# A change to a kernel

A Trainium2 kernel in Tile for eight cores. Each change is traced through the code before it is run; then its result is given, and at the end why.

## The inputs

From the reference program:

~~~python
kernel_name = 'mk_flamingo_gated_d1_seqx_r2_a8a510'
~~~

The reference program's inputs, by name, type and shape, before any split over the cores:

~~~text
x: bfloat16 [2, 2048, 512]
ctx_1024: bfloat16 [2, 154, 512]
g_xattn: bfloat16 [1]
g_ffn: bfloat16 [1]
L0_ffn_gate_w: bfloat16 [8, 512]
L0_ffn_expert_w: bfloat16 [8, 512, 512]
~~~

## The kernel

This version passes the check below.

~~~python
import contextlib
import numpy as np
import ml_dtypes
import concourse.bass as bass
from concourse import mybir
A = mybir.AluOpType
AF = mybir.ActivationFunctionType
AX = mybir.AxisListType
F32 = mybir.dt.float32
BF = mybir.dt.bfloat16
BIG = 1e30
R, T, C = 154, 2048, 512
NCH, W = 32, 64
S = R + NCH - 1
NU = 9
NG, FL = 14, 14
GF0 = [round(g * (S - FL) / (NG - 1)) for g in range(NG)]
RP = 160
EPS = 1e-5
PERM = np.concatenate([np.r_[0:39], np.r_[115:154], np.r_[39:115]])
def input_shard_spec():
    return {"x": ("core_a", None, None), "ctx_1024": ("core_a", None, None)}
def constants():
    k = {}
    k["ident"] = np.eye(128, dtype=np.float32)
    sel = np.zeros((4, 128, 2, NG, 128), np.float32)
    rowi = np.zeros((4, 128, FL), np.float32)
    for q in range(4):
        for g in range(NG):
            for u in range(NU):
                c = 8 * q + u - 1
                m = NU * g + u
                if c < 0:
                    rowi[q, m, :] = -1.0
                    continue
                sel[q, 64 + c, 0, g, m] = 1.0
                sel[q, 32 + (NCH - 1 - c), 1, g, m] = 1.0
                rowi[q, m, :] = GF0[g] + np.arange(FL) - c
    k["sel"] = sel.reshape(4, 128, 2 * NG * 128)
    k["rowi"] = rowi
    kill = np.zeros((64, 1), np.float32)
    kill[[0, 32], 0] = BIG
    k["kill"] = kill
    ones = np.zeros((24, 78), np.float32)
    ones[[3, 7, 11], :] = 1.0
    k["onesel"] = ones
    k["iota"] = np.broadcast_to(np.r_[PERM, -1, -1].astype(np.float32), (128, R + 2)).copy()
    s16 = np.zeros((16, 128), np.float32)
    sr = np.zeros((78, 10, 128), np.float32)
    for e in range(8):
        s16[e, 16 * e:16 * e + 16] = 1.0
        for m in range(10):
            for i in range(16):
                r = 16 * (m % 5) + i
                if r < (78, 76)[m // 5]:
                    sr[r, m, 16 * e + i] = 1.0
    k["sel16"] = s16
    k["selr"] = sr.reshape(78, 1280)
    return k
def kernel(tc, ins, outs):
    nc = tc.nc
    K = constants()
    bfc = lambda a: a.astype(ml_dtypes.bfloat16)
    d_ident = nc.inline_tensor(K["ident"], name="c_ident")
    d_sel = nc.inline_tensor(K["sel"], name="c_sel")
    d_rowi = nc.inline_tensor(K["rowi"], name="c_rowi")
    d_kill = nc.inline_tensor(K["kill"], name="c_kill")
    d_ones = nc.inline_tensor(bfc(K["onesel"]), name="c_ones")
    d_identb = nc.inline_tensor(bfc(K["ident"]), name="c_identb")
    d_iota = nc.inline_tensor(K["iota"], name="c_iota")
    es = contextlib.ExitStack()
    order = contextlib.ExitStack()
    order.enter_context(tc.manual_schedule())
    with es:
        P = es.enter_context(tc.sbuf_pool(name="main", bufs=1))
        pT = es.enter_context(tc.psum_pool(name="pT", bufs=2))
        pD = es.enter_context(tc.psum_pool(name="pD", bufs=3))
        early = contextlib.ExitStack()
        pE = early.enter_context(tc.psum_pool(name="pE", bufs=2))
        E0 = early.enter_context(tc.sbuf_pool(name="early", bufs=1))
        wave = contextlib.ExitStack()
        WV = wave.enter_context(tc.sbuf_pool(name="wave", bufs=1, side="right"))
        late = contextlib.ExitStack()
        L0 = late.enter_context(tc.sbuf_pool(name="late", bufs=1, side="right"))
        x = ins["x"][0]
        ctx = ins["ctx_1024"][0]
        pid = nc.sync.partition_id()
        q = pid % 4
        ORDER = (0, 3, 1, 2)
        xn, xT = {}, {}
        xv = x.rearrange("(n t p) c -> n p t c", p=128, t=4)
        def load_nat(n):
            xn[n] = E0.tile([128, 4, C], BF, name=f"xn{n}")
            for z in range(2):
                nc.sync.dma_start(out=xn[n][:, 2 * z:2 * z + 2, :], in_=xv[n][:, 2 * z:2 * z + 2, :])
        junk = P.tile([128, 512], BF, name="junk")
        nc.vector.memset(junk[:], 0.0)
        identb = P.tile([128, 128], BF, name="identb")
        nc.scalar.dma_start(out=identb[:], in_=d_identb[:])
        cx = [P.tile([78, C], BF, name="cx0"), P.tile([76, C], BF, name="cx1")]
        nc.scalar.dma_start(out=cx[0][0:39, :], in_=ctx[0:39, :])
        nc.scalar.dma_start(out=cx[0][39:78, :], in_=ctx[115:154, :])
        kill = P.tile([64, 1], F32, name="kill")
        nc.scalar.dma_start(out=kill[:], in_=d_kill[:])
        ident = P.tile([128, 128], F32, name="ident")
        ones24 = P.tile([24, 78], BF, name="ones24")
        nc.scalar.dma_start(out=ones24[:], in_=d_ones[:])
        load_nat(0)
        load_nat(3)
        nc.sync.dma_start(out=cx[1][:], in_=ctx[39:115, :])
        nc.sync.dma_start(out=ident[:], in_=d_ident[:])
        load_nat(1)
        load_nat(2)
        for n in (1, 2):
            xT[n] = E0.tile([128, 4, 512], BF, name=f"xT{n}")
            for k in range(4):
                nc.sync.dma_start_transpose(xT[n][:, k, :], x[n * 512:(n + 1) * 512, k * 128:(k + 1) * 128])
        xq = P.tile([128, 4, C], BF, name="xq")
        gw = P.tile([8, C], BF, name="gw")
        def load_q():
            nc.sync.dma_start(out=xq[:], in_=x.rearrange("(q b p) c -> q p b c", q=4, p=128)[bass.ds(q, 1)].rearrange("o p b c -> (o p) b c"))
            nc.sync.dma_start(out=gw[:], in_=ins["L0_ffn_gate_w"][:])
        wv = ins["L0_ffn_expert_w"].rearrange("(z e) d c -> z (e d) c", z=2)
        WTs = [L0.tile([128, 4, 2048], BF, name=f"WT{z}") for z in range(2)]
        wparts = iter([(z, k) for z in range(2) for k in range(4)])
        def load_w():
            z, k = next(wparts)
            nc.sync.dma_start_transpose(WTs[z][:, k, :], wv[z, :, k * 128:(k + 1) * 128])
        warm = P.tile([1, 1], F32, name="warm")
        nc.scalar.activation(warm[:], junk[0:1, 0:1], AF.Sqrt)
        pj = pE.tile([128, 512], F32, name="pj", bufs=1)
        def spin(n, to=None):
            for _ in range(n):
                nc.tensor.matmul((to or pj)[:], junk[:, 0:128], junk[:], start=True, stop=True)
        def transpose_x(n, t, eng):
            if n not in xT:
                xT[n] = E0.tile([128, 4, 512], BF, name=f"xT{n}")
            pt = pE.tile([128, 4, 128], BF, name="ptx")
            for k in range(4):
                nc.tensor.transpose(pt[:, k, :], xn[n][:, t, k * 128:(k + 1) * 128], identb[:])
            eng(xT[n][:, :, t * 128:(t + 1) * 128], pt[:])
            if n == 0 or t < 2:
                spin(1)
        dD = nc.dram_tensor("dD", [2, 4, 170, 512], F32)
        dDv = dD[:].rearrange("h n r c -> (h n) r c")
        big = E0.tile([8, 512], F32, name="big")
        nc.gpsimd.memset(big[:], BIG)
        for r0 in (0, 162):
            nc.gpsimd.dma_start(out=dDv[:, r0:r0 + 8, :].rearrange("a r c -> r a c"),
                                in_=big[:].unsqueeze(1).to_broadcast([8, 8, 512]))
        g2 = P.tile([128, 2], BF, name="g2")
        nc.gpsimd.dma_start(out=g2[:, 0:1], in_=ins["g_xattn"][:].unsqueeze(0).to_broadcast([128, 1]))
        nc.gpsimd.dma_start(out=g2[:, 1:2], in_=ins["g_ffn"][:].unsqueeze(0).to_broadcast([128, 1]))
        DR = WV.tile([128, S + 1, W + 1], F32, name="DR")
        Dk, rt = DR[0:64], DR[64:128]
        NB = 4
        mt = [P.tile([64, W + 1], F32, name=f"mt{i}") for i in range(NB)]
        nc.gpsimd.memset(Dk[:, 0:24, :], BIG)
        nc.gpsimd.memset(Dk[:, 161:S + 1, :], BIG)
        nc.gpsimd.tensor_copy(Dk[:, 0:S, 0:1], kill[:].unsqueeze(2).to_broadcast([64, S, 1]))
        nc.gpsimd.memset(mt[0][:], BIG)
        nc.gpsimd.memset(mt[0][0:1, 1:2], 0.0)
        nc.gpsimd.memset(mt[0][32:33, 1:2], 0.0)
        nc.gpsimd.memset(rt[:, 0, :], BIG)
        ctxTa = P.tile([128, 4, R + 1], BF, name="ctxTa")
        nc.gpsimd.memset(ctxTa[:, :, R:R + 1], 1.0)
        ctxTd = P.tile([128, 4, R], BF, name="ctxTd")
        augA = P.tile([24, R], BF, name="augA")
        augD = P.tile([24, R], BF, name="augD")
        cvs = {}
        def context_sums(b, nr, c0):
            Qc = E0.tile([78, 4], F32, name=f"Qc{b}")
            sq = E0.tile([78, C], BF, name="sq", bufs=2)
            nc.vector.memset(Qc[:], 0.0)
            nc.vector.memset(Qc[:, 1:2], 1.0)
            nc.scalar.activation(sq[0:nr, :], cx[b][:], AF.Square, accum_out=Qc[0:nr, 0:1])
            nc.scalar.activation(sq[0:nr, :], cx[b][:], AF.Copy, accum_out=Qc[0:nr, 2:3])
            cv = E0.tile([78, 24], BF, name=f"cv{b}")
            r1 = E0.tile([78, 4], F32, name=f"r1{b}")
            r2 = E0.tile([78, 4], F32, name=f"r2{b}")
            nc.gpsimd.tensor_copy(cv[:, 0:4], Qc[:])
            nc.gpsimd.tensor_tensor(r1[:], Qc[:], cv[:, 0:4], A.subtract)
            nc.gpsimd.tensor_copy(cv[:, 4:8], cv[:, 0:4])
            nc.gpsimd.tensor_copy(cv[:, 12:16], r1[:])
            nc.gpsimd.tensor_copy(cv[:, 8:12], cv[:, 0:4])
            nc.gpsimd.tensor_tensor(r2[:], r1[:], cv[:, 12:16], A.subtract)
            nc.gpsimd.tensor_copy(cv[:, 16:20], cv[:, 12:16])
            nc.gpsimd.tensor_copy(cv[:, 20:24], r2[:])
            cvs[b] = cv
        def context_t(b, nr, c0):
            pt = pT.tile([128, 4, 128], BF, name="pt", tag="t")
            for k in range(4):
                nc.tensor.transpose(pt[:, k, 0:nr], cx[b][:, k * 128:(k + 1) * 128], identb[0:nr, 0:nr])
            nc.scalar.copy(ctxTa[:, :, c0:c0 + nr], pt[:, :, 0:nr])
            nc.scalar.copy(ctxTd[:, :, c0:c0 + nr], pt[:, :, 0:nr][:, :, ::-1])
        def context_a(b, nr, c0):
            pa = pT.tile([24, 128], BF, name="pa", tag="t")
            nc.tensor.transpose(pa[:, 0:nr], cvs[b][0:nr, :], identb[0:nr, 0:nr])
            nc.scalar.copy(augA[:, c0:c0 + nr], pa[:, 0:nr])
            nc.scalar.copy(augD[:, c0:c0 + nr], pa[:, 0:nr][:, ::-1])
        BL = ((0, 78, 0), (1, 76, 78))
        taug, R2 = {}, {}
        def bn(st, ns, lo, hi):
            for i in range(lo, hi):
                nc.vector.bn_stats(st[:, i, :], xn[ns[i // 4]][:, i % 4, :])
        def act_bn(st, ns, tiles):
            k = len(tiles)
            sm = E0.tile([128, k, 2], F32, name="sm")
            for j, i in enumerate(tiles):
                for v, f in enumerate((AF.Copy, AF.Square)):
                    junk2 = E0.tile([128, C], BF, name="junk2", bufs=2)
                    nc.scalar.activation(junk2[:], xn[ns[i // 4]][:, i % 4, :], f, accum_out=sm[:, j, v:v + 1])
            t = tiles[0]
            sl = st[:, t:t + k, :]
            nc.gpsimd.tensor_scalar(sl[:, :, 1], sm[:, :, 0], 1.0 / C, None, A.mult)
            sq2 = E0.tile([128, k], F32, name="sq2")
            nc.gpsimd.memset(sl[:, :, 5], 0.0)
            nc.gpsimd.tensor_tensor(sq2[:], sl[:, :, 1], sm[:, :, 0], A.mult)
            nc.gpsimd.tensor_copy(sl[:, :, 4], sl[:, :, 1])
            nc.gpsimd.tensor_tensor(sl[:, :, 2], sm[:, :, 1], sq2[:], A.subtract)
        def stats(st, ns, between=None):
            Q = E0.tile([128, 8, 4], F32, name="Q", bufs=2)
            w = [E0.tile([128, 8], F32, name=f"w{i}", bufs=2) for i in range(5)]
            me, mo = st[:, :, 1], st[:, :, 4]
            nc.vector.tensor_tensor(w[1][:], me, mo, A.subtract)
            nc.vector.tensor_tensor(w[2][:], st[:, :, 2], st[:, :, 5], A.add)
            nc.vector.tensor_tensor(w[0][:], me, mo, A.add)
            nc.vector.scalar_tensor_tensor(w[1][:], w[1][:], 0.25, w[1][:], A.mult, A.mult)
            nc.vector.tensor_scalar(w[2][:], w[2][:], 1.0 / C, EPS, A.mult, A.add)
            nc.vector.tensor_scalar(Q[:, :, 2], w[0][:], -0.5, None, A.mult)
            nc.vector.tensor_tensor(w[2][:], w[2][:], w[1][:], A.add)
            nc.scalar.activation(w[4][:], w[2][:], AF.Sqrt)
            if between:
                between()
            nc.vector.tensor_scalar(w[1][:], w[2][:], -EPS, -256.0, A.add, A.mult)
            nc.vector.reciprocal(w[3][:], w[4][:])
            nc.vector.tensor_scalar(Q[:, :, 0], w[4][:], -0.5, None, A.mult)
            nc.vector.tensor_scalar(Q[:, :, 3], w[3][:], -2.0, None, A.mult)
            nc.vector.tensor_tensor(Q[:, :, 1], w[1][:], w[3][:], A.mult)
            V = E0.tile([128, 8, 24], BF, name="V", bufs=2)
            e1 = E0.tile([128, 8, 4], F32, name="e1", bufs=2)
            nc.vector.tensor_copy(V[:, :, 0:4], Q[:])
            nc.vector.tensor_tensor(e1[:], Q[:], V[:, :, 0:4], A.subtract)
            nc.vector.tensor_copy(V[:, :, 4:8], e1[:])
            nc.vector.tensor_tensor(V[:, :, 8:12], e1[:], V[:, :, 4:8], A.subtract)
            nc.vector.tensor_copy(V[:, :, 12:20], V[:, :, 0:8])
            nc.vector.tensor_copy(V[:, :, 20:24], V[:, :, 0:4])
            return Q, V
        def scale_rows(n):
            pr = pT.tile([78, 512], F32, name="pr", tag="t")
            nc.tensor.matmul(pr[:], ones24[:], taug[n][:], start=True, stop=True)
            return pr
        def keep_scale(n, pr):
            R2[n] = E0.tile([78, 512], F32, name=f"R2{n}")
            nc.scalar.copy(R2[n][:], pr[:])
        def rows_of(V, ns):
            for i, n in enumerate(ns):
                pv = pE.tile([24, 512], BF, name="pv", tag="ptx")
                for t in range(4):
                    nc.tensor.transpose(pv[:, t * 128:(t + 1) * 128], V[:, 4 * i + t, :], identb[:])
                taug[n] = E0.tile([24, 512], BF, name=f"taug{n}")
                (nc.vector.tensor_copy if n in (3, 1) else nc.scalar.copy)(taug[n][:], pv[:])
        def dots(b, h, n):
            _, nr, c0 = BL[b]
            cT = ctxTd if h == 0 else ctxTa
            m = n if h == 0 else 3 - n
            rv = (lambda ap: ap) if h == 0 else (lambda ap: ap[:, ::-1])
            pd = pD.tile([78, 512], F32, name="pd", tag="d")
            for k in range(4):
                nc.tensor.matmul(pd[0:nr, :], cT[:, k, c0:c0 + nr], rv(xT[m][:, k, :]), start=(k == 0), stop=False)
            return pd
        def dist(jobs, vec, pds=None):
            def front(i):
                b, h, n = jobs[i]
                _, nr, c0 = BL[b]
                au = augD if h == 0 else augA
                m = n if h == 0 else 3 - n
                rv = (lambda ap: ap) if h == 0 else (lambda ap: ap[:, ::-1])
                pd = pds[i] if pds else dots(b, h, n)
                if vec:
                    keep_scale(m, scale_rows(m))
                nc.tensor.matmul(pd[0:nr, :], au[:, c0:c0 + nr], rv(taug[m][:]), start=False, stop=True)
                dq = E0.tile([78, 512], F32, name="dq", bufs=3)
                if vec:
                    nc.vector.scalar_tensor_tensor(dq[0:nr, :], pd[0:nr, :], 0.0, rv(R2[m][0:nr, :]), A.min, A.mult)
                else:
                    dn = E0.tile([78, 512], F32, name="dn", bufs=3)
                    nc.scalar.activation(dn[0:nr, :], pd[0:nr, :], AF.Relu, scale=-1.0)
                    nc.gpsimd.tensor_tensor(dq[0:nr, :], dn[0:nr, :], rv(R2[m][0:nr, :]), A.mult)
                return dq
            def back(i, dq):
                b, h, n = jobs[i]
                nr = BL[b][1]
                de = E0.tile([78, 512], F32, name="de", bufs=3)
                nc.scalar.activation(de[0:nr, :], dq[0:nr, :], AF.Sqrt, scale=1.0 if vec else -1.0)
                if b == 0:
                    nc.sync.dma_start(out=dD[h, n, 123:162, :], in_=de[39:78, :])
                    nc.sync.dma_start(out=dD[h, n, 8:47, :], in_=de[0:39, :])
                else:
                    nc.sync.dma_start(out=dD[h, n, 47:123, :], in_=de[0:76, :])
                if i % 2 == 1:
                    if b == 0 and n == 0:
                        fetch_pair(0, 0)
                        load_q()
                    elif b == 0 and n == 1:
                        fetch_pair(0, 1)
                        load_w()
                    else:
                        if waiting:
                            fetch_pair(*waiting.pop())
                            load_w()
                        waiting.append((b, n))
            waiting = []
            def fetch_pair(b, n):
                for g in range(2):
                    fetch(g, n, *((0, 39) if b == 0 else (39, 77)))
            q = []
            for i in range(len(jobs)):
                q.append(front(i))
                if i >= 1:
                    back(i - 1, q[i - 1])
            back(len(jobs) - 1, q[-1])
            for w in waiting:
                fetch_pair(*w)
        def fetch(h, n, a, b):
            off = ((h * 4 + n) * 170 + 161 - a) * 512
            src = bass.AP(dD, off, [[512 + W, 8], [-512, b - a], [1, W]])
            l0 = 32 * h + 8 * n
            nc.sync.dma_start(out=Dk[l0:l0 + 8, 8 * n + a:8 * n + b, 1:W + 1], in_=src)
        rot = [31] + list(range(31))
        def step(s):
            m = mt[s % NB]
            nc.vector.tensor_tensor_scan(rt[:, s + 1, :], m[:], Dk[:, s, :], BIG, A.min, A.add)
            if s + 1 < S:
                m1 = mt[(s + 1) % NB]
                nc.vector.stream_shuffle(m1[:, 0:1], rt[:, s + 1, W:W + 1], rot)
                nc.vector.tensor_tensor(m1[:, 1:W + 1], rt[:, s + 1, 0:W], rt[:, s + 1, 1:W + 1], A.min)
            nc.vector.tensor_tensor(Dk[32:64, s, 0:W], rt[32:64, s + 1, 0:W], rt[32:64, s, 0:W], A.min)
            if s == 0:
                nc.vector.memset(Dk[32:33, 0, 0:1], 0.0)
        sts = [E0.tile([128, 8, 6], F32, name=f"st{i}") for i in range(2)]
        spin(8)
        context_sums(*BL[0])
        context_t(*BL[0])
        for t in range(4):
            transpose_x(0, t, nc.scalar.copy)
        bn(sts[0], (0, 3), 0, 8)
        transpose_x(3, 0, nc.scalar.copy)
        transpose_x(3, 1, nc.scalar.copy)
        context_a(*BL[0])
        def rest():
            for t in (2, 3):
                transpose_x(3, t, nc.vector.tensor_copy)
        Q0, V0 = stats(sts[0], (0, 3), rest)
        d0 = dots(0, 0, 0)
        d1 = dots(0, 1, 0)
        act_bn(sts[1], (1, 2), (0, 1))
        rows_of(V0, (0, 3))
        bn(sts[1], (1, 2), 2, 3)
        dist([(0, 0, 0), (0, 1, 0)], True, (d0, d1))
        act_bn(sts[1], (1, 2), (7,))
        bn(sts[1], (1, 2), 3, 7)
        context_sums(*BL[1])
        d0 = dots(0, 0, 1)
        d1 = dots(0, 1, 1)
        spin(3)
        Q1, V1 = stats(sts[1], (1, 2))
        step(0)
        context_t(*BL[1])
        rows_of(V1, (1, 2))
        step(1)
        dist([(0, 0, 1), (0, 1, 1)], True, (d0, d1))
        context_a(*BL[1])
        dist([(0, h, n) for n in (2, 3) for h in range(2)] + [(1, h, n) for n in range(4) for h in range(2)], False)
        load_w()
        load_w()
        for a, b in ((77, 115), (115, 161)):
            for n in range(4):
                for h in range(2):
                    fetch(h, n, a, b)
        d16 = nc.inline_tensor(bfc(K["sel16"]), name="c_sel16")
        dsr = nc.inline_tensor(bfc(K["selr"]), name="c_selr")
        sel16 = P.tile([16, 128], BF, name="sel16")
        nc.sync.dma_start(out=sel16[:], in_=d16[:])
        selr = P.tile([78, 10, 128], BF, name="selr")
        nc.sync.dma_start(out=selr[:], in_=dsr[:].rearrange("p (m c) -> p m c", m=10))
        early.close()
        X0 = es.enter_context(tc.sbuf_pool(name="products", bufs=1))
        pS = es.enter_context(tc.psum_pool(name="pS", bufs=1))
        pj = pS.tile([128, 512], F32, name="pj2")
        th = P.tile([128, 2], F32, name="th")
        nc.scalar.activation(th[:], g2[:], AF.Tanh)
        xqT = P.tile([128, 4, 512], BF, name="xqT")
        for b in range(4):
            pt = pT.tile([128, 4, 128], BF, name="ptq", tag="t")
            for k in range(4):
                nc.tensor.transpose(pt[:, k, :], xq[:, b, k * 128:(k + 1) * 128], identb[:])
            nc.scalar.copy(xqT[:, :, b * 128:(b + 1) * 128], pt[:])
        gT = P.tile([128, 4, 8], BF, name="gT")
        pg = pT.tile([128, 4, 8], BF, name="pg", tag="t")
        for k in range(4):
            nc.tensor.transpose(pg[:, k, :], gw[:, k * 128:(k + 1) * 128], identb[0:8, 0:8])
        nc.scalar.copy(gT[:], pg[:])
        mhalf = P.tile([128, 1], F32, name="mhalf")
        nc.gpsimd.memset(mhalf[:], -0.5)
        onesb = P.tile([128, 128], BF, name="onesb")
        nc.gpsimd.memset(onesb[:], 1.0)
        psg = pT.tile([128, 8], F32, name="psg", tag="t")
        for k in range(4):
            nc.tensor.matmul(psg[:], onesb[:], gT[:, k, :], start=(k == 0), stop=(k == 3))
        SG = P.tile([128, 8], F32, name="SG")
        nc.scalar.copy(SG[:], psg[:])
        iota = P.tile([128, R + 2], F32, name="iota")
        nc.gpsimd.dma_start(out=iota[:], in_=d_iota[:])
        XG = P.tile([128, 4, 8], F32, name="XG")
        px = pT.tile([128, 4, 8], F32, name="px", tag="t")
        for b in range(4):
            for k in range(4):
                nc.tensor.matmul(px[:, b, :], xqT[:, k, b * 128:(b + 1) * 128], gT[:, k, :], start=(k == 0), stop=(k == 3))
        nc.scalar.copy(XG[:], px[:])
        blocks = ((0, 78, 0), (1, 77, 78))
        CWd = nc.dram_tensor("CWd", [8, RP, C], BF)
        zero = L0.tile([3, 8, C], BF, name="zero")
        nc.gpsimd.memset(zero[:], 0.0)
        nc.gpsimd.dma_start(out=CWd[:, 78:80, :].rearrange("e i c -> i e c"), in_=zero[0:2])
        nc.gpsimd.dma_start(out=CWd[:, 157:160, :].rearrange("e i c -> i e c"), in_=zero[:])
        CG = [P.tile([nr, 16], BF, name=f"CG{b}") for b, nr, _ in blocks]
        tscale = P.tile([128, 1], F32, name="tscale")
        nc.gpsimd.memset(tscale[64:128, :], 1.0)
        nc.gpsimd.tensor_copy(tscale[0:76, :], th[0:76, 0:1])
        for b, nr, c0 in blocks:
            ts = th[0:nr, 0:1] if b == 0 else tscale[0:nr, :]
            pc = pT.tile([nr, 8], F32, name="pc", tag="t")
            for k in range(4):
                nc.tensor.matmul(pc[:], ctxTa[:, k, c0:c0 + nr], gT[:, k, :], start=(k == 0), stop=(k == 3))
            cg = P.tile([nr, 8], F32, name=f"cgf{b}")
            nc.scalar.mul(cg[:], pc[:], ts)
            nc.gpsimd.tensor_copy(CG[b][:, 0:8], cg[:])
            nc.gpsimd.tensor_tensor(CG[b][:, 8:16], cg[:], CG[b][:, 0:8], A.subtract)
        CWp = X0.tile([128, 10, 512], BF, name="CWp")
        XW = X0.tile([128, 4, 8, 512], BF, name="XW")
        for z in range(2):
            WT = WTs[z]
            for b, nr, c0 in blocks:
                ts = th[0:nr, 0:1] if b == 0 else tscale[0:nr, :]
                cwt = L0.tile([nr, 4, 512], BF, name=f"cwt{b}")
                for e in range(4):
                    pw = pD.tile([nr, 512], F32, name="pw", tag="d")
                    for k in range(4):
                        nc.tensor.matmul(pw[:], ctxTa[:, k, c0:c0 + nr], WT[:, k, e * 512:(e + 1) * 512], start=(k == 0), stop=(k == 3))
                    nc.scalar.mul(cwt[:, e, :], pw[:], ts)
                nc.gpsimd.dma_start(out=CWd[4 * z:4 * z + 4, 80 * b:80 * b + nr, :].rearrange("e i c -> i e c"), in_=cwt[:])
            for b in range(4):
                for e in range(4):
                    pw = pD.tile([128, 512], F32, name="pw", tag="d")
                    for k in range(4):
                        nc.tensor.matmul(pw[:], xqT[:, k, b * 128:(b + 1) * 128], WT[:, k, e * 512:(e + 1) * 512], start=(k == 0), stop=(k == 3))
                    nc.scalar.copy(XW[:, b, 4 * z + e, :], pw[:])
        for e in range(8):
            nc.gpsimd.dma_start(out=CWp[16 * e:16 * e + 16, :, :], in_=CWd[e].rearrange("(m i) c -> i m c", i=16))
        SW16 = P.tile([16, C], BF, name="SW16")
        nc.gpsimd.memset(SW16[0:8, :], 0.0)
        nc.gpsimd.dma_start(out=SW16[8:16, :], in_=CWd[:, 156, :])
        late.close()
        nc.scalar.activation(warm[:], th[0:1, 0:1], AF.Exp)
        for t in range(2, S):
            step(t)
        SR = es.enter_context(tc.sbuf_pool(name="search", bufs=1))
        sel = SR.tile([128, 2, NG, 128], F32, name="sel")
        nc.sync.dma_start(out=sel[:], in_=d_sel[bass.ds(q, 1), :, :].rearrange("o p (a g m) -> (o p) a g m", a=2, g=NG))
        rowi = P.tile([128, FL], F32, name="rowi")
        nc.sync.dma_start(out=rowi[:], in_=d_rowi[bass.ds(q, 1), :, :].rearrange("o p f -> (o p) f"))
        FH = FL // 2
        pH = wave.enter_context(tc.psum_pool(name="pH", bufs=1))
        H = [pH.tile([128, FH, W], F32, name=f"H{j}") for j in range(2)]
        jobs = []
        for g in range(NG):
            for j in range(2):
                f = GF0[g] + FH * j
                jobs.append((max(f + FH - 1, S - 1 - f), g, j, f))
        jobs.sort()
        cnt = [0, 0]
        for _, g, j, f in jobs:
            cnt[j] += 1
            nrev = DR[:, S - f - FH:S - f, 0:W][:, ::-1, ::-1]
            nc.tensor.matmul(H[j][:], sel[:, 0, g, :], DR[:, f + 1:f + 1 + FH, 1:W + 1], start=(cnt[j] == 1), stop=False)
            nc.tensor.matmul(H[j][:], sel[:, 1, g, :], nrev, start=False, stop=(cnt[j] == NG))
        hm = SR.tile([128, 2, W], F32, name="hm")
        for j in range(2):
            nc.vector.tensor_reduce(hm[:, j, :], H[j][:].rearrange("p f k -> p k f"), AX.X, A.min)
        hmin = SR.tile([128, W], F32, name="hmin")
        nc.vector.tensor_tensor(hmin[:], hm[:, 0, :], hm[:, 1, :], A.min)
        NM = NG * NU
        spin(4)
        p1 = pT.tile([W, 128], F32, name="p1", tag="t")
        nc.tensor.transpose(p1[:], hmin[:], ident[:])
        Eq = SR.tile([128, FL, W], BF, name="Eq")
        for j in range(2):
            nc.vector.tensor_tensor(Eq[:, FH * j:FH * j + FH], H[j][:], hmin[:].unsqueeze(1).to_broadcast([128, FH, W]), A.is_equal)
        nc.vector.tensor_tensor(Eq[:], Eq[:], rowi[:].unsqueeze(2).to_broadcast([128, FL, W]), A.mult)
        hx = SR.tile([128, W], F32, name="hx")
        nc.vector.tensor_reduce(hx[:], Eq[:].rearrange("p f k -> p k f"), AX.X, A.max)
        spin(8)
        p3 = pT.tile([W, 128], F32, name="p3", tag="t")
        nc.tensor.transpose(p3[:], hx[:], ident[:])
        spin(14)
        best = SR.tile([W, NU], F32, name="best")
        gu = lambda t: t[:, 0:NM].rearrange("p (g u) -> p g u", g=NG)
        nc.vector.tensor_reduce(best[:], gu(p1).rearrange("p g u -> p u g"), AX.X, A.min)
        win = SR.tile([W, NG, NU], F32, name="win")
        nc.vector.tensor_tensor(win[:], gu(p1), best[:].unsqueeze(1).to_broadcast([W, NG, NU]), A.is_equal)
        nc.vector.tensor_tensor(win[:], win[:], gu(p3), A.mult)
        hi = P.tile([W, NU], F32, name="hi")
        nc.vector.tensor_reduce(hi[:], win[:].rearrange("p g u -> p u g"), AX.X, A.max)
        sh = P.tile([W, NU], F32, name="sh")
        nc.vector.stream_shuffle(sh[:], hi[:], rot)
        lo = P.tile([W, NU], F32, name="lo")
        nc.vector.scalar_tensor_tensor(lo[:, 1:NU], sh[:, 1:NU], 1.0, hi[:, 1:NU], A.add, A.min)
        sx = P.tile([W, NU], F32, name="sx")
        nc.vector.tensor_copy(sx[0:1, 1:NU], sh[32:33, 0:NU - 1])
        nc.vector.tensor_copy(sx[32:33, 1:NU], sh[0:1, 1:NU])
        for k in (0, 32):
            nc.vector.scalar_tensor_tensor(lo[k:k + 1, 1:NU], sx[k:k + 1, 1:NU], 1.0, hi[k:k + 1, 1:NU], A.add, A.min)
        hl = P.tile([128, 2, 4], F32, name="hl")
        for m in range(2):
            for n, v in enumerate((hi, lo)):
                (nc.vector.tensor_copy if n else nc.scalar.copy)(
                    hl[W * m:W * m + W, n, :], v[:, 1:NU].rearrange("k (b m) -> k m b", m=2)[:, m, :])
        wave.close()
        TL = es.enter_context(tc.sbuf_pool(name="tail", bufs=3, side="right"))
        xout = TL.tile([128, 4, C], BF, name="xout", bufs=1)
        every = TL.tile([128, 4, 8, C], BF, name="every", bufs=1)
        pR = es.enter_context(tc.psum_pool(name="pR", bufs=2))
        D = [dict() for _ in range(4)]
        def path(b):
            ge = TL.tile([128, R + 2], BF, name="ge")
            M = TL.tile([128, R + 2], BF, name="M")
            nc.vector.tensor_scalar(ge[:], iota[:], hl[:, 1, b:b + 1], None, A.is_ge)
            nc.vector.scalar_tensor_tensor(M[:], iota[:], hl[:, 0, b:b + 1], ge[:], A.is_le, A.mult)
            pm = pT.tile([78, 2, 128], BF, name="pm", tag="t")
            for h in range(2):
                nc.tensor.transpose(pm[:, h, :], M[:, 78 * h:78 * h + 78], identb[:])
            Pn = TL.tile([78, 2, 128], BF, name="Pn", bufs=4)
            nc.scalar.copy(Pn[:], pm[:])
            D[b]["Pn"] = Pn
        def spread(b):
            Pn = D[b]["Pn"]
            Pr = TL.tile([128, 10, 128], BF, name="Pr")
            for m0, m1 in ((0, 4), (4, 8), (8, 10)):
                pr = pR.tile([128, 4, 128], F32, name="prr", tag="r")
                for m in range(m0, m1):
                    nc.tensor.matmul(pr[:, m - m0, :], selr[:, m, :], Pn[:, m // 5, :], start=True, stop=True)
                nc.scalar.copy(Pr[:, m0:m1, :], pr[:, 0:m1 - m0, :])
            D[b]["Pr"] = Pr
        def attend(b):
            Pn = D[b]["Pn"]
            pe = pD.tile([128, 512], F32, name="pe", tag="d")
            nc.tensor.matmul(pe[:], Pn[:, 0, :], cx[0][:], start=True, stop=False)
            nc.tensor.matmul(pe[:], Pn[0:76, 1, :], cx[1][:], start=False, stop=True)
            pl = pT.tile([128, 8], F32, name="pl", tag="t")
            nc.tensor.matmul(pl[:], ident[:], XG[:, b, :], start=True, stop=False)
            for v in range(2):
                nc.tensor.matmul(pl[:], Pn[:, 0, :], CG[0][:, 8 * v:8 * v + 8], start=False, stop=False)
                nc.tensor.matmul(pl[:], Pn[0:76, 1, :], CG[1][0:76, 8 * v:8 * v + 8], start=False, stop=(v == 1))
            y = TL.tile([128, 512], F32, name="y", bufs=4)
            nc.vector.scalar_tensor_tensor(y[:], pe[:], th[:, 0:1], xq[:, b, :], A.mult, A.add)
            bs = TL.tile([128, 6], F32, name="bs")
            nc.vector.bn_stats(bs[:], y[:])
            mv = TL.tile([128, 2], F32, name="mv")
            nc.vector.bn_aggr(mv[:], bs[:])
            ve = TL.tile([128, 1], F32, name="ve")
            nc.vector.tensor_scalar(ve[:], mv[:, 1:2], EPS, None, A.add)
            rs = TL.tile([128, 1], F32, name="rs")
            nc.gpsimd.tensor_tensor(rs[:], ve[:], mhalf[:], A.pow)
            nm = TL.tile([128, 1], F32, name="nm")
            nc.vector.tensor_scalar(nm[:], mv[:, 0:1], -1.0, None, A.mult)
            lg = TL.tile([128, 8], F32, name="lg")
            nc.vector.scalar_tensor_tensor(lg[:], SG[:], nm[:], pl[:], A.mult, A.add)
            top = TL.tile([128, 8], F32, name="top")
            nc.vector.max(top[:], lg[:])
            D[b].update(y=y, rs=rs, lg=lg, top=top, nm=nm)
        def route_a(b):
            d = D[b]
            nb = TL.tile([128, 1], F32, name="nb")
            nc.vector.scalar_tensor_tensor(nb[:], d["top"][:, 0:1], -1.0, d["rs"][:], A.mult, A.mult)
            ex = TL.tile([128, 8], F32, name="ex")
            nc.scalar.activation(ex[:], d["lg"][:], AF.Exp, bias=nb[:], scale=d["rs"][:])
            d["ex"] = ex
        def route_b(b):
            d = D[b]
            mx = TL.tile([128, 8], F32, name="mx")
            den = TL.tile([128, 1], F32, name="den")
            nc.vector.scalar_tensor_tensor(mx[:], d["lg"][:], d["top"][:, 1:2], d["ex"][:], A.is_ge, A.mult, accum_out=den[:])
            rd = TL.tile([128, 1], F32, name="rd")
            nc.vector.reciprocal(rd[:], den[:])
            rg = TL.tile([128, 1], F32, name="rg")
            nc.vector.scalar_tensor_tensor(rg[:], d["rs"][:], th[:, 1:2], rd[:], A.mult, A.mult)
            ae = TL.tile([128, 8], F32, name="ae")
            nc.vector.tensor_scalar(ae[:], mx[:], rg[:], None, A.mult)
            a16 = TL.tile([128, 16], BF, name="a16")
            nc.vector.tensor_copy(a16[:, 0:8], ae[:])
            nc.vector.tensor_scalar(a16[:, 8:16], ae[:], d["nm"][:], None, A.mult)
            pa = pT.tile([16, 128], BF, name="pa16", tag="t")
            nc.tensor.transpose(pa[:], a16[:], identb[:])
            aT = TL.tile([16, 128], BF, name="aT")
            nc.scalar.copy(aT[:], pa[:])
            pr = pT.tile([128, 128], F32, name="par", tag="t")
            nc.tensor.matmul(pr[:], sel16[:], aT[:], start=True, stop=True)
            Ar = TL.tile([128, 128], BF, name="Ar")
            nc.scalar.copy(Ar[:], pr[:])
            Dg = TL.tile([128, 8, 128], BF, name="Dg")
            aeb = TL.tile([128, 8], BF, name="aeb")
            nc.gpsimd.tensor_copy(aeb[:], ae[:])
            nc.gpsimd.tensor_tensor(Dg[:, 4:8, :], identb[:].unsqueeze(1).to_broadcast([128, 4, 128]),
                                    aeb[:, 4:8].unsqueeze(2).to_broadcast([128, 4, 128]), A.mult)
            for e in range(4):
                nc.scalar.mul(Dg[:, e, :], identb[:], ae[:, e:e + 1])
            d.update(aT=aT, Ar=Ar, Dg=Dg)
        def route_c(b):
            d = D[b]
            Pp = TL.tile([128, 10, 128], BF, name="Pp")
            nc.vector.tensor_tensor(Pp[:], d["Pr"][:], d["Ar"][:].unsqueeze(1).to_broadcast([128, 10, 128]), A.mult)
            d["Pp"] = Pp
        def mix_x(b):
            d = D[b]
            po = pD.tile([128, 512], F32, name="po", tag="d")
            for e in range(8):
                nc.tensor.matmul(po[:], d["Dg"][:, e, :], XW[:, b, e, :], start=(e == 0), stop=False)
            d["po"] = po
        def mix_c(b):
            d = D[b]
            nc.tensor.matmul(d["po"][:], d["aT"][:], SW16[:], start=False, stop=False)
            for m in range(10):
                nc.tensor.matmul(d["po"][:], d["Pp"][:, m, :], CWp[:, m, :], start=False, stop=(m == 9))
        def add(b):
            nc.vector.tensor_tensor(xout[:, b, :], D[b]["po"][:], D[b]["y"][:], A.add)
        for f, b in ((path, 0), (path, 1), (attend, 0), (spread, 0), (route_a, 0), (path, 2), (path, 3), (route_b, 0),
                     (attend, 1), (spread, 1), (route_a, 1), (route_c, 0), (mix_x, 0), (route_b, 1),
                     (attend, 2), (spread, 2), (route_a, 2), (mix_c, 0), (route_c, 1), (mix_x, 1), (route_b, 2),
                     (add, 0), (attend, 3), (spread, 3), (route_a, 3), (mix_c, 1), (route_c, 2), (mix_x, 2), (route_b, 3),
                     (add, 1), (mix_c, 2), (route_c, 3), (mix_x, 3), (add, 2), (mix_c, 3), (add, 3)):
            f(b)
        order.close()
        with tc.collective(replica_groups=[list(range(8))], shared_outs=[every[:, b] for b in range(4)], sems=4) as cc:
            for b in range(4):
                cc.remote_dma_broadcast_einops(every[:, b], xout[:, b, :], remote_sem=cc.sems[b], repeat="R p f -> S p R f")
            for b in range(4):
                cc.wait_inc(cc.sems[b], 16, acquire=[every[:, b]])
        for b in range(4):
            for n in range(2):
                ov = outs[0][n].rearrange("(q b p) c -> b p q c", q=4, p=128)
                nc.sync.dma_start(out=ov[b], in_=every[:, b, 4 * n:4 * n + 4, :])
~~~

## The check

Each version is built for the chip and then run in the instruction-level simulator with its race detector on. The run must end, and the outputs must be finite and agree with the reference within bounds. A version can fail by a data race, a semaphore race, a deadlock, NaN or inf, wrong values, a read of memory that it has not written, or a refusal by the build. The simulator fills memory that was never written with NaN and refuses most reads of bytes that still belong to an earlier tile. Tile gives a tile its slot at its first write; tiles of one tag take their slots in the order in which the code first writes them, while other ready work may be reordered; a deadlock over slots is found when the kernel is built.

## Change 1, to the kernel above

~~~diff
--- before.py
+++ after.py
@@ -14,7 +14,9 @@
 S = R + NCH - 1
 NU = 9
 NG, FL = 14, 14
-GF0 = [round(g * (S - FL) / (NG - 1)) for g in range(NG)]
+HS = S // 2
+GF0 = [round(g * (HS - FL) / (NG // 2 - 1)) for g in range(NG // 2)]
+GF0 += [HS + round(g * (S - HS - FL) / (NG // 2 - 1)) for g in range(NG // 2)]
 RP = 160
 EPS = 1e-5
 PERM = np.concatenate([np.r_[0:39], np.r_[115:154], np.r_[39:115]])
@@ -23,7 +25,7 @@
 def constants():
     k = {}
     k["ident"] = np.eye(128, dtype=np.float32)
-    sel = np.zeros((4, 128, 2, NG, 128), np.float32)
+    sel = np.zeros((4, 128, NG, 128), np.float32)
     rowi = np.zeros((4, 128, FL), np.float32)
     for q in range(4):
         for g in range(NG):
@@ -33,10 +35,11 @@
                 if c < 0:
                     rowi[q, m, :] = -1.0
                     continue
-                sel[q, 64 + c, 0, g, m] = 1.0
-                sel[q, 32 + (NCH - 1 - c), 1, g, m] = 1.0
+                p0 = 64 if g < NG // 2 else 0
+                sel[q, p0 + c, g, m] = 1.0
+                sel[q, p0 + 32 + (NCH - 1 - c), g, m] = 1.0
                 rowi[q, m, :] = GF0[g] + np.arange(FL) - c
-    k["sel"] = sel.reshape(4, 128, 2 * NG * 128)
+    k["sel"] = sel.reshape(4, 128, NG * 128)
     k["rowi"] = rowi
     kill = np.zeros((64, 1), np.float32)
     kill[[0, 32], 0] = BIG
@@ -276,7 +279,7 @@
                 au = augD if h == 0 else augA
                 m = n if h == 0 else 3 - n
                 rv = (lambda ap: ap) if h == 0 else (lambda ap: ap[:, ::-1])
-                pd = pds[i] if pds else dots(b, h, n)
+                pd = pds[i] if pds and i < len(pds) else dots(b, h, n)
                 if vec:
                     keep_scale(m, scale_rows(m))
                 nc.tensor.matmul(pd[0:nr, :], au[:, c0:c0 + nr], rv(taug[m][:]), start=False, stop=True)
@@ -302,8 +305,8 @@
                     if b == 0 and n == 0:
                         fetch_pair(0, 0)
                         load_q()
-                    elif b == 0 and n == 1:
-                        fetch_pair(0, 1)
+                    elif b == 0 and n < 3:
+                        fetch_pair(0, n)
                         load_w()
                     else:
                         if waiting:
@@ -335,7 +338,10 @@
                 m1 = mt[(s + 1) % NB]
                 nc.vector.stream_shuffle(m1[:, 0:1], rt[:, s + 1, W:W + 1], rot)
                 nc.vector.tensor_tensor(m1[:, 1:W + 1], rt[:, s + 1, 0:W], rt[:, s + 1, 1:W + 1], A.min)
-            nc.vector.tensor_tensor(Dk[32:64, s, 0:W], rt[32:64, s + 1, 0:W], rt[32:64, s, 0:W], A.min)
+            nt = Dk[32:64, s, 0:W] if s < S - HS else rt[32:64, S - s, W:0:-1]
+            nc.vector.tensor_tensor(nt, rt[32:64, s + 1, 0:W], rt[32:64, s, 0:W], A.min)
+            if s >= HS:
+                nc.gpsimd.tensor_copy(Dk[0:32, S - 1 - s, 0:W], rt[0:32, s + 1, W:0:-1])
             if s == 0:
                 nc.vector.memset(Dk[32:33, 0, 0:1], 0.0)
         sts = [E0.tile([128, 8, 6], F32, name=f"st{i}") for i in range(2)]
@@ -363,7 +369,7 @@
         context_sums(*BL[1])
         d0 = dots(0, 0, 1)
         d1 = dots(0, 1, 1)
-        spin(3)
+        d2 = dots(0, 0, 2)
         Q1, V1 = stats(sts[1], (1, 2))
         step(0)
         context_t(*BL[1])
@@ -371,8 +377,7 @@
         step(1)
         dist([(0, 0, 1), (0, 1, 1)], True, (d0, d1))
         context_a(*BL[1])
-        dist([(0, h, n) for n in (2, 3) for h in range(2)] + [(1, h, n) for n in range(4) for h in range(2)], False)
-        load_w()
+        dist([(0, h, n) for n in (2, 3) for h in range(2)] + [(1, h, n) for n in range(4) for h in range(2)], False, (d2,))
         load_w()
         for a, b in ((77, 115), (115, 161)):
             for n in range(4):
@@ -466,8 +471,8 @@
         for t in range(2, S):
             step(t)
         SR = es.enter_context(tc.sbuf_pool(name="search", bufs=1))
-        sel = SR.tile([128, 2, NG, 128], F32, name="sel")
-        nc.sync.dma_start(out=sel[:], in_=d_sel[bass.ds(q, 1), :, :].rearrange("o p (a g m) -> (o p) a g m", a=2, g=NG))
+        sel = SR.tile([128, NG, 128], F32, name="sel")
+        nc.sync.dma_start(out=sel[:], in_=d_sel[bass.ds(q, 1), :, :].rearrange("o p (g m) -> (o p) g m", g=NG))
         rowi = P.tile([128, FL], F32, name="rowi")
         nc.sync.dma_start(out=rowi[:], in_=d_rowi[bass.ds(q, 1), :, :].rearrange("o p f -> (o p) f"))
         FH = FL // 2
@@ -482,9 +487,11 @@
         cnt = [0, 0]
         for _, g, j, f in jobs:
             cnt[j] += 1
-            nrev = DR[:, S - f - FH:S - f, 0:W][:, ::-1, ::-1]
-            nc.tensor.matmul(H[j][:], sel[:, 0, g, :], DR[:, f + 1:f + 1 + FH, 1:W + 1], start=(cnt[j] == 1), stop=False)
-            nc.tensor.matmul(H[j][:], sel[:, 1, g, :], nrev, start=False, stop=(cnt[j] == NG))
+            if g < NG // 2:
+                src = DR[:, f + 1:f + 1 + FH, 1:W + 1]
+            else:
+                src = DR[:, S - f - FH:S - f, 0:W][:, ::-1, ::-1]
+            nc.tensor.matmul(H[j][:], sel[:, g, :], src, start=(cnt[j] == 1), stop=(cnt[j] == NG))
         hm = SR.tile([128, 2, W], F32, name="hm")
         for j in range(2):
             nc.vector.tensor_reduce(hm[:, j, :], H[j][:].rearrange("p f k -> p k f"), AX.X, A.min)
~~~

### Trace

1. Hunks in order.
   - `GF0` is split at `HS`.
   - `sel` loses its axis of 2 and gets a partition base `p0`.
   - `front` may take a short `pds`.
   - `back` sends b=0, n=2 through the direct `fetch_pair`/`load_w` branch.
   - `step` redirects `nt` into `rt` and adds a Pool copy into `Dk[0:32]`.
   - `spin(3)` becomes `d2 = dots(0, 0, 2)` (tag "d", 3 PSUM slots).
   - The long `dist` gets `(d2,)`, and one of the two trailing `load_w()` goes.
   - The `sel` tile and its DMA shrink.
   - The search does one matmul per job instead of two.

2. Coverage. S = 154+32-1 = 185 and HS = 92. The first seven starts are 0, 13, ..., 78, covering frames 0..91. The rest are 92, 105, 118, 132 (39.5 rounds to 40), 145, 158, 171. Each gap is at most 14, and 171+13 = 184. Every frame is covered and no block crosses 91/92. `rowi` uses the same `GF0`, so the labels follow.

3. Does `rt[32:64, S - s, W:0:-1]` hold what the search reads? It is used for s >= 93. At s=93 it writes row 92, in the middle (s=140) row 45, and at s=184 row 1. Value j goes to column 64-j. For g<7, frame F and column k need the reverse value of step 184-F at j=63-k. That lands in row 185-(184-F) = F+1, column k+1, which is exactly what `DR[:, f + 1:f + 1 + FH, 1:W + 1]` reads. The last such frame, 91, needs step 93, the first redirected one. Partition `64+32+31-c` matches.

4. Does that write destroy an input? Step 93 reads rt rows 94 and 93 and writes row 92; later steps read higher rows and write lower ones. Row 92 was last wanted at step 92. The slice has 64 elements, equal to both inputs, and all of them start at partition 96.

5. Pool copy: `nc.gpsimd.tensor_copy(Dk[0:32, S - 1 - s, 0:W], rt[0:32, s + 1, W:0:-1])` for s >= 92. At s=92 it writes row 92 from rt row 93, and at s=184 row 0 from row 185. The g>=7 branch reads row 184-F, column 63-k, which holds rt column k+1 of row F+1, as wanted. The scan of step 92 read `Dk[:, 92, :]` before this copy in program order, and later scans read rows 93 and up. Tile tracks the DVE-to-Pool read-after-write and write-after-read on `DR`. Both operands are in SBUF. The copy moves partitions 64..95 to 0..31; the Trainium skill, in "GPSIMD Engine Reference", gives core k its own 16 partitions for ordinary compute and does not say how differing start partitions are treated. That stays a small residual risk.

6. Other partitions under zero weights: could they be unwritten? Rows 0..92 of `Dk` come from the memset of rows 0:24, the fetches and the `kill` column. rt row 0 is memset and the others come from scans. Largest sums are finite, and times zero they vanish. 7*64 = 448 fp32 columns fit one bank. `start=(cnt[j] == 1)`, `stop=(cnt[j] == NG)` opens and closes each of the 14-matmul groups once.

7. `sel`: host array [4,128,14*128], tile [128,14,128], rearrangement with g=14. Shapes agree, and the tile is half its old size.

8. `d2`: tag "d" has 3 slots. The first pair takes slots 0 and 1, the next pair 2 and 0, and `d2` slot 1. The old `d1` in slot 1 was read by its `scalar_tensor_tensor` in the earlier `dist`, so the slot can be released. The second `dist` is given both of its tiles and allocates no further "d". In the third, i=0 is job (0,0,2), which matches `d2`; i=1 takes slot 2, already consumed. `xT[2]` comes from the transposing DMAs, and `dots(0, 1, 1)` already reads it (m = 2). `ctxTd` columns 0..77 are written by `context_t(*BL[0])`. `R2[2]` is set by job (0,1,1), m = 2. No slot cycle appears. `spin(3)` only filled `pj`, and nothing reads its result.

9. `load_w` count. `wparts` has 8 entries, z in 0..1 and k in 0..3. Each call writes one `WTs[z][:, k, :]`.
   Old: the second `dist` makes 1 call. In the third, i=1 (0,n=2) finds `waiting` empty, so no call; i=3, 5, 7, 9, 11 make 5, total 6. The two trailing calls make 8.
   New: the second `dist` makes 1. In the third, i=1 (b=0, n=2) takes `elif b == 0 and n < 3`, so 2. i=3 (b=0, n=3) goes to `else` with `waiting` still empty, because n=2 was not appended: no call, only an append. i=5 makes 3, i=7 makes 4, i=9 makes 5, i=11 makes 6. One trailing `load_w()` makes 7.

10. Is the eighth call elsewhere? The first `dist` (n=0) calls `load_q`, not `load_w`. The final `for w in waiting: fetch_pair(*w)` loads no weights. No other caller is printed. The new early call for n=2 only replaces the one that i=3 used to make, so removing a trailing call drops a real load. The last entry, z=1, k=3, is never issued.

11. Who else writes `WTs[1][:, 3, :]`? `WTs` are tiles of `L0`, filled solely by `dma_start_transpose` in `load_w`. In the z=1 pass, `WT[:, k, e * 512:(e + 1) * 512]` is read for k=3 in the `pw` matmuls, first with `ctxTa[:, 3, ...]`. Those bytes, 2048 bf16 per partition, were never written. `next(wparts)` does not raise, since fewer calls than entries are made.

12. Fetch coverage: do the distances still all arrive? (0,0), (0,1) and (0,2) are direct; (0,3) and (1,0..2) are popped, and (1,3) is flushed at the end. All eight pairs are fetched, so `Dk` is complete. The fault is confined to weights.

13. Weighing. The search rearrangement closes on its indices. The missing eighth weight load is certain on every schedule and is met at the z=1 products, before most wavefront steps matter. The forecast is a read of never-written memory by the `pw` matmul at z=1, k=3. NaN reaching the output would be its consequence if the read itself were not reported.

Verdict before the run: it reads memory that it has not written, or goes out of bounds (chance of passing: 3 in 100).

### Result

The version read memory that it had not written, or went out of bounds.

~~~text
concourse.bass_interp.WorkerFailure: Worker process crashed during simulation: 1 (exit code 1), 2 (exit code 1), 3 (exit code 1), 4 (exit code 1), 5 (exit code 1), 6 (exit code 1), 7 (exit code 1), 8 (exit code 1)
Worker 1 raised RuntimeError: Attempt to read data for sbuf tensor WT1_159 (id: 22) accessed memory that's uninitialized
(The other workers' errors are in this exception's `raised`, and on stderr.)
~~~

## Trying a fix

Steps 9 to 11 found this fault: seven `load_w()` calls for eight `wparts` entries leave z=1, k=3 unloaded. The message's `WT1_159` is the tile `WT1`, in `WTs[1]`, read by Worker 1. The repair restores the trailing call the change removed.

~~~diff
--- before.py
+++ after.py
@@ -380,4 +380,5 @@
         dist([(0, h, n) for n in (2, 3) for h in range(2)] + [(1, h, n) for n in range(4) for h in range(2)], False, (d2,))
         load_w()
+        load_w()
         for a, b in ((77, 115), (115, 161)):
             for n in range(4):
~~~

The calls become 1 in the second `dist`, 5 in the third and 2 after it, so all 8 entries of `wparts` are issued and `next` is never called a ninth time. No tile or slot is added. What remains is a fault hidden behind the first, in the Pool copy between partitions 64..95 and 0..31 or the reversed writes into `rt`; their row arithmetic closes, so a pass is likely. Chance of passing: 90 in 100.

The patched version passed the check.

The run confirms the count: with eight calls the check passes, in the simulator and not on a chip. The patch cures the fault by issuing the missing transpose. It takes back one removed line and keeps the direct branch for n=2, `d2`, the redirected `nt`, the Pool copy and the single search matmul. A `load_w()` in the `else` branch while `waiting` is empty would also make eight calls.

## Why change 1 failed

The deciding rule, that memory never written may as a rule not be read, comes from the checker; the missing writer comes from the code. Before the change the second trailing `load_w()` protected these lines.

A chip would be harmed too. No instruction loads those bytes, so the products for experts 4 to 7 would use whatever SBUF held (not run).

The trace in hindsight. The forecast was right, and by the real cause. Steps 9 to 11 decided it and they hold. Step 8's slot assignment and step 3's row arithmetic recount correctly, as do the starts 92, 105, 118, 132, 145, 158, 171. The patched version keeps the redirected `nt`, the Pool copy, `d2` and the single search matmul, so in the simulator those doubts are closed. Step 5 left the Pool copy from partitions 64..95 to 0..31 as a residual doubt; the simulator pass settles nothing about that on a chip.

To carry over. When a change moves iterations between branches that consume a Python iterator of loads and also drops a trailing call, run the whole loop by hand and compare the number of calls with the number of slices later read. A branch that loads directly but stops appending to the waiting list can cost the next iteration its load.
